# First full version of a masked cross-attention, output-projection and two-layer feed-forward block in raw Bass with hand-placed semaphores

A Trainium2 kernel in raw Bass, reviewed for correctness before it was run.

## The reference

~~~python
import numpy as np
import jax
import jax.numpy as jnp
def _softmax(x, axis=-1):
    return jax.nn.softmax(x, axis=axis)
def _gelu(x):
    return jax.nn.gelu(x, approximate=True)
def _silu(x):
    return jax.nn.silu(x)
def _sigmoid(x):
    return jax.nn.sigmoid(x)
def _layernorm(x, axis=-1, eps=1e-05):
    m = jnp.mean(x, axis=axis, keepdims=True)
    v = jnp.var(x, axis=axis, keepdims=True)
    return (x - m) / jnp.sqrt(v + eps)
def _scatter_add(tgt, idx, src, axis=0):
    return tgt.at[idx].add(src)
def _segment_sum(src, seg, n):
    return jax.ops.segment_sum(src, seg, n)
kernel_name = 'mk_rec_standalone_d1_rec_r8_6bdfae'
def setup_inputs(seed: int=0):
    np.random.seed(seed)
    _w = jnp.asarray
    def _rec_inputs():
        import jax
        import jax.numpy as jnp
        _rk = jax.random.key(seed)
        r_M = -0.00340659 + 1.00146 * jax.random.normal(jax.random.fold_in(_rk, 1), (512, 512), jnp.float32)
        r_mask = jax.random.bernoulli(jax.random.fold_in(_rk, 2), 0.8999, (1, 512, 6250))
        return (r_M, r_mask)
    r_M, r_mask = _rec_inputs()
    def _L0_rec_setup():
        import jax, jax.numpy as jnp
        import numpy as np
        HEADS = 8
        DIM_HEADS = 64
        LN_EPS = 1e-05
        def layer_norm(x):
            mu = jnp.mean(x, axis=-1, keepdims=True)
            var = jnp.var(x, axis=-1, keepdims=True)
            return (x - mu) / jnp.sqrt(var + LN_EPS)
        key = jax.random.key(seed)
        ks = jax.random.split(key, 12)
        e, n, M_dim, d = (256, 6250, 512, 256)
        inner = HEADS * DIM_HEADS
        s = lambda fan: 1.0 / np.sqrt(fan)
        return {'M': jax.random.normal(ks[0], (e, M_dim), jnp.float32), 'x': jax.random.normal(ks[1], (n, d), jnp.float32), 'mask': jax.random.bernoulli(ks[2], 0.9, (1, e, n)), 'Wq': jax.random.normal(ks[3], (inner, M_dim), jnp.float32) * s(M_dim), 'Wkv': jax.random.normal(ks[4], (2 * inner, d), jnp.float32) * s(d), 'bkv': jax.random.normal(ks[5], (2 * inner,), jnp.float32) * 0.01, 'Wo': jax.random.normal(ks[6], (M_dim, inner), jnp.float32) * s(inner), 'bo': jax.random.normal(ks[7], (M_dim,), jnp.float32) * 0.01, 'W1': jax.random.normal(ks[8], (4 * M_dim, M_dim), jnp.float32) * s(M_dim), 'b1': jax.random.normal(ks[9], (4 * M_dim,), jnp.float32) * 0.01, 'W2': jax.random.normal(ks[10], (M_dim, 4 * M_dim), jnp.float32) * s(4 * M_dim), 'b2': jax.random.normal(ks[11], (M_dim,), jnp.float32) * 0.01}
    _L0_rec_all = _L0_rec_setup()
    _L0_rec_in = {k: v for k, v in _L0_rec_all.items() if k in ('x', 'Wq', 'Wkv', 'bkv', 'Wo', 'bo', 'W1', 'b1', 'W2', 'b2')}
    del _L0_rec_all
    return {'r_M': r_M, 'r_mask': r_mask, 'L0_rec_x': _L0_rec_in['x'], 'L0_rec_Wq': _L0_rec_in['Wq'], 'L0_rec_Wkv': _L0_rec_in['Wkv'], 'L0_rec_bkv': _L0_rec_in['bkv'], 'L0_rec_Wo': _L0_rec_in['Wo'], 'L0_rec_bo': _L0_rec_in['bo'], 'L0_rec_W1': _L0_rec_in['W1'], 'L0_rec_b1': _L0_rec_in['b1'], 'L0_rec_W2': _L0_rec_in['W2'], 'L0_rec_b2': _L0_rec_in['b2']}
def reference(r_M, r_mask, L0_rec_x, L0_rec_Wq, L0_rec_Wkv, L0_rec_bkv, L0_rec_Wo, L0_rec_bo, L0_rec_W1, L0_rec_b1, L0_rec_W2, L0_rec_b2):
    import jax
    import jax.numpy as jnp
    def _L0_rec_ref(M, x, mask, Wq, Wkv, bkv, Wo, bo, W1, b1, W2, b2):
        import jax, jax.numpy as jnp
        import numpy as np
        HEADS = 8
        DIM_HEADS = 64
        LN_EPS = 1e-05
        def layer_norm(x):
            mu = jnp.mean(x, axis=-1, keepdims=True)
            var = jnp.var(x, axis=-1, keepdims=True)
            return (x - mu) / jnp.sqrt(var + LN_EPS)
        e, M_dim = M.shape
        h, dh = (HEADS, DIM_HEADS)
        q = (M @ Wq.T).reshape(e, h, dh).transpose(1, 0, 2)
        kv = x @ Wkv.T + bkv
        k, v = jnp.split(kv, 2, axis=-1)
        n = x.shape[0]
        k = k.reshape(n, h, dh).transpose(1, 0, 2)
        v = v.reshape(n, h, dh).transpose(1, 0, 2)
        sim = jnp.einsum('hid,hjd->hij', q, k) * dh ** (-0.5)
        sim = jnp.where(mask, sim, -1000000000.0)
        attn = jax.nn.softmax(sim, axis=-1)
        out = jnp.einsum('hij,hjd->hid', attn, v)
        out = out.transpose(1, 0, 2).reshape(e, h * dh)
        out = out @ Wo.T + bo
        m = layer_norm(out + M)
        ffn = jax.nn.relu(m @ W1.T + b1) @ W2.T + b2
        z = layer_norm(ffn + m)
        return z
    y = _L0_rec_ref(r_M, L0_rec_x, r_mask, L0_rec_Wq, L0_rec_Wkv, L0_rec_bkv, L0_rec_Wo, L0_rec_bo, L0_rec_W1, L0_rec_b1, L0_rec_W2, L0_rec_b2)
    return y
_drawn_inputs = setup_inputs
def setup_inputs(seed=0):
    import zlib
    import numpy as np
    out = dict(_drawn_inputs(seed))
    spreads = {}
    factors = {'L0_rec_bkv': 5.271, 'L0_rec_bo': 5.614, 'L0_rec_b1': 8.0, 'L0_rec_b2': 6.723}
    for name, (base, spread) in spreads.items():
        noise = np.random.default_rng([zlib.crc32(name.encode()), seed]).standard_normal(out[name].shape)
        drawn = base * np.exp(spread * noise) if base else spread * noise
        out[name] = jnp.asarray(drawn.astype(out[name].dtype))
    for name, factor in factors.items():
        out[name] = (out[name] * factor).astype(out[name].dtype)
    return out
~~~

## The kernel

A first version; none has passed the check yet.

The kernel computes the whole block in one launch. It walks 6250 keys in seven chunks of 896 with a running (online) softmax, and the middle five chunks run inside a hardware loop on each engine. Most projections, the scores and the feed-forward matmuls split fp32 into float32r high and low parts to keep near-fp32 accuracy. One static schedule drives PE, ACT, DVE and Pool in the same order, two PSUM slots are shared by scores, values and keys, and streamed feed-forward weights are double-buffered.

~~~python
from contextlib import ExitStack
import concourse.bass as bass
from concourse import mybir
from concourse.alu_op_type import AluOpType as ALU
ACT = mybir.ActivationFunctionType
F32 = mybir.dt.float32
F32R = mybir.dt.float32r
BF16 = mybir.dt.bfloat16
U8 = mybir.dt.uint8
P = 128
E = 512
N = 6250
D = 256
DM = 512
INNER = 512
HEADS = 8
DH = 64
FF = 2048
QT = E // P
PAIRS = HEADS // 2
U = 2 * QT
KT = 7
CHUNK = KT * P
CHUNKS = -(-N // CHUNK)
NPAD = CHUNKS * CHUNK
HALF = CHUNK // 2
TV = 2 * KT
FT = FF // P
DC = D // P
MC = DM // P
BIG = 2.0 ** 100
EPS = 1e-5
HALVES = [(half, to) for half in range(2) for to in range(2)]
SCALE = DH ** -0.5
TERMS = ((0, 0), (0, 1), (1, 0))
Q_SLOTS = PAIRS
V_SLOTS = -(-KT // 2)
PRE = Q_SLOTS + PAIRS
BODY = PAIRS * U + V_SLOTS + PAIRS
def chunk_schedule(first, last):
    out = []
    def weave(p, k, tv):
        out.extend([("S", p, 0), ("S", p, 1), ("E", p, 0)])
        if p >= 1:
            out.append(("Z", p - 1, 0))
        done = 2
        if p == 0:
            if not first:
                out.append(("C", -1, 0))
            for v in range(V_SLOTS):
                out.append(("V", 0, v))
                if v == 0 and not first:
                    out.extend([("F", -1, 0), ("A", -1, 0)])
                for _ in range(2):
                    if done < U:
                        out.extend([("S", p, done), ("E", p, done - 1)])
                        done += 1
        else:
            if p >= 2:
                out.append(("C", p - 2, 0))
            if p == 1 and not last:
                out.append(("X", 0, 0))
            out.extend([("T", tv, 0), ("T", tv, 1)])
            if p >= 2:
                out.extend([("F", p - 2, 0), ("A", p - 2, 0)])
            for n in range(TV):
                if n + 2 < TV:
                    out.append(("T", tv, n + 2))
                out.append(("W", tv, n))
                while done < U and (done - 1) * TV <= (n + 1) * (U - 1):
                    out.extend([("S", p, done), ("E", p, done - 1)])
                    done += 1
        while done < U:
            out.extend([("S", p, done), ("E", p, done - 1)])
            done += 1
        out.append(("E", p, U - 1))
    for p in range(PAIRS):
        weave(p, 0, p - 1)
    tail = PAIRS - 1
    if not last:
        out.extend([("K", 0, 0)])
    out.extend([("C", tail - 1, 0), ("Z", tail, 0)])
    if not last:
        out.extend([("K", 1, 0), ("K", 2, 0)])
    out.extend([("F", tail - 1, 0), ("A", tail - 1, 0)])
    if not last:
        out.extend([("K", 3, 0)])
    out.extend([("T", tail, 0), ("T", tail, 1)])
    for n in range(TV):
        if n + 2 < TV:
            out.append(("T", tail, n + 2))
        out.append(("W", tail, n))
    if last:
        out.extend([("C", tail, 0), ("F", tail, 0), ("A", tail, 0)])
    return out
def build(nc, x, mask, mt, mn, wq, wk, wv, bk, bv, wo, bo, w1, b1, w2, b2, out):
    with ExitStack() as ctx:
        def sb(name, shape, dt, where=ctx):
            return where.enter_context(nc.sbuf_tensor(name, shape, dt))
        def psum(name, shape):
            return ctx.enter_context(nc.psum_tensor(name, shape, F32))
        def sem(name):
            return ctx.enter_context(nc.semaphore(name))
        slot = psum("slot", [P, 2, 2, 512])
        tp = psum("tp", [P, 2, 512])
        outT = psum("outT", [P, 512])
        back = psum("back", [P, 512])
        ident = sb("ident", [P, P], F32)
        q2 = [sb("q2_hi", [P, HEADS, E], F32R), sb("q2_lo", [P, HEADS, E], F32R)]
        acc = sb("acc", [P, PAIRS, QT, P], F32)
        bk_sb = sb("bk_sb", [P, PAIRS], F32)
        bv_sb = sb("bv_sb", [P, PAIRS], F32)
        b1_sb = sb("b1_sb", [P, FT], F32)
        bo_sb = sb("bo_sb", [P, DM], F32)
        b2_sb = sb("b2_sb", [P, DM], F32)
        negmax_old = sb("negmax_old", [P, PAIRS, U], F32)
        negmax = sb("negmax", [P, PAIRS, U], F32)
        drop = sb("drop", [P, PAIRS, U], F32)
        alpha = sb("alpha", [P, PAIRS, U], F32)
        psumrow = sb("psumrow", [P, PAIRS, U], F32)
        total = sb("total", [P, PAIRS, U], F32)
        inv = sb("inv", [P, PAIRS, U], F32)
        att = ctx.enter_context(ExitStack())
        wk2 = [sb("wk_hi", [P, DC, INNER], F32R, att), sb("wk_lo", [P, DC, INNER], F32R, att)]
        wv2 = [sb("wv_hi", [P, DC, INNER], F32R, att), sb("wv_lo", [P, DC, INNER], F32R, att)]
        x_raw = sb("x_raw", [P, DC, CHUNK], F32, att)
        x2 = [sb("x_hi", [P, DC, CHUNK], F32R, att), sb("x_lo", [P, DC, CHUNK], F32R, att)]
        kst = sb("kst", [P, HEADS, CHUNK], F32R, att)
        val = sb("val", [P, KT, INNER], F32, att)
        mask_raw = sb("mask_raw", [P, QT, CHUNK], U8, att)
        lower = sb("lower", [P, QT, CHUNK], BF16, att)
        pT = sb("pT", [P, 4, E], F32, att)
        outT_sb = sb("outT_sb", [P, E], F32, att)
        pro = att.enter_context(ExitStack())
        prob = sb("prob", [P, 2, U, CHUNK], F32, pro)
        pro.close()
        pre = att.enter_context(ExitStack())
        mt_raw = sb("mt_raw", [P, MC, E], F32, pre)
        wq_raw = sb("wq_raw", [P, MC, INNER], F32, pre)
        mt2 = [sb("mt_hi", [P, MC, E], F32R, pre), sb("mt_lo", [P, MC, E], F32R, pre)]
        wq2 = [sb("wq_hi", [P, MC, INNER], F32R, pre), sb("wq_lo", [P, MC, INNER], F32R, pre)]
        wk_raw = sb("wk_raw", [P, DC, INNER], F32, pre)
        wv_raw = sb("wv_raw", [P, DC, INNER], F32, pre)
        pre.close()
        att.close()
        ao2 = [sb("ao_hi", [P, PAIRS, E], F32R), sb("ao_lo", [P, PAIRS, E], F32R)]
        wo_raw = sb("wo_raw", [P, PAIRS, DM], F32)
        wo2 = [sb("wo_hi", [P, PAIRS, DM], F32R), sb("wo_lo", [P, PAIRS, DM], F32R)]
        m_res = sb("m_res", [P, QT, DM], F32)
        norm = sb("norm", [P, QT, DM], F32)
        stats = sb("stats", [P, QT, 6], F32)
        meanvar = sb("meanvar", [P, QT, 2], F32)
        var_eps = sb("var_eps", [P, QT], F32)
        minus_half = sb("minus_half", [P, 1], F32)
        rstd = sb("rstd", [P, QT], F32)
        mT2 = [sb("mT_hi", [P, MC, E], F32R), sb("mT_lo", [P, MC, E], F32R)]
        w1_raw = sb("w1_raw", [P, 2, MC, P], F32)
        w12 = [sb("w1_hi", [P, 2, MC, P], F32R), sb("w1_lo", [P, 2, MC, P], F32R)]
        w2_raw = sb("w2_raw", [P, 2, DM], F32)
        w22 = [sb("w2_hi", [P, 2, DM], F32R), sb("w2_lo", [P, 2, DM], F32R)]
        hid = sb("hid", [P, 2, E], F32)
        hid2 = [sb("hid_hi", [P, 2, E], F32R), sb("hid_lo", [P, 2, E], F32R)]
        mt_in, wq_in, wk_in, wv_in = sem("mt_in"), sem("wq_in"), sem("wk_in"), sem("wv_in")
        x_in, mask_in, bias_in = sem("x_in"), sem("mask_in"), sem("bias_in")
        wo_in, mres_in, w1_in, w2_in = sem("wo_in"), sem("mres_in"), sem("w1_in"), sem("w2_in")
        out_done = sem("out_done")
        zeroed, ident_ready = sem("zeroed"), sem("ident_ready")
        mt_hi, wq_hi, wk_hi, wv_hi = sem("mt_hi_s"), sem("wq_hi_s"), sem("wk_hi_s"), sem("wv_hi_s")
        mt_lo, wq_lo, wk_lo, wv_lo = sem("mt_lo_s"), sem("wq_lo_s"), sem("wk_lo_s"), sem("wv_lo_s")
        xhi_ready, xlo_ready = sem("xhi_ready"), sem("xlo_ready")
        filled = [sem("filled0"), sem("filled1")]
        drained = [sem("drained0"), sem("drained1")]
        qhi_done, khi_done = sem("qhi_done"), sem("khi_done")
        lower_ready = sem("lower_ready")
        exp_done = sem("exp_done")
        tp_filled = [sem("tp_filled0"), sem("tp_filled1")]
        tp_copied = [sem("tp_copied0"), sem("tp_copied1")]
        pv_done = sem("pv_done")
        outT_copied, back_filled = sem("outT_copied"), sem("back_filled")
        acc_scaled, acc_added = sem("acc_scaled"), sem("acc_added")
        drop_ready, alpha_ready = sem("drop_ready"), sem("alpha_ready")
        total_scaled, stats_kept = sem("total_scaled"), sem("stats_kept")
        inv_ready, norm_ready = sem("inv_ready"), sem("norm_ready")
        aoT_filled, aohi, aolo = sem("aoT_filled"), sem("aohi_s"), sem("aolo_s")
        wohi, wolo, mres_ready = sem("wohi_s"), sem("wolo_s"), sem("mres_ready")
        proj_done, m_ready, ln_step, mres2 = sem("proj_done"), sem("m_ready"), sem("ln_step"), sem("mres2")
        mT_filled, mThi, mTlo = sem("mT_filled"), sem("mThi_s"), sem("mTlo_s")
        w1hi, w1lo, w2hi, w2lo = sem("w1hi_s"), sem("w1lo_s"), sem("w2hi_s"), sem("w2lo_s")
        hid_filled, hidhi, hid_f32, hidlo = sem("hid_filled"), sem("hidhi_s"), sem("hid_f32"), sem("hidlo_s")
        half_ready, var_kept = sem("half_ready"), sem("var_kept")
        var_ready, rstd_ready = sem("var_ready"), sem("rstd_ready")
        down_done, z_ready = sem("down_done"), sem("z_ready")
        def in_register(eng, value):
            return value if isinstance(value, int) else eng.snap(value)
        def rows(half):
            return slice(DH * half, DH * half + DH)
        def slot_use(c, i):
            g = PRE + i
            return g % 2, c * (BODY // 2) + g // 2
        def slot_plan(sched):
            plan, i = {}, 0
            for step in sched:
                if step[0] in "SVK":
                    plan[step] = i
                    i += 1
            return plan
        def pair_no(c, p):
            return c * PAIRS + p
        def chunks(eng, body):
            body(0, chunk_schedule(True, False))
            mid = chunk_schedule(False, False)
            with eng.Fori(1, CHUNKS - 1) as c:
                body(c, mid)
            body(CHUNKS - 1, chunk_schedule(False, True))
        def hidden_tiles(eng, body):
            for j in range(2):
                body(0, j)
            with eng.Fori(2, FT - 3, 2) as i:
                for j in range(2):
                    body(i, j)
            for j in range(2):
                body(FT - 2, j)
        def per_head(stat, p):
            v = stat[:, p, :].rearrange("p (h t) -> p t h", h=2)
            return v.unsqueeze(3).to_broadcast([P, QT, 2, DH])
        def by_head(t):
            return t.rearrange("p t (h d) -> p t h d", h=2)
        block = ctx.enter_context(nc.Block())
        @block.sync
        def _(sp):
            sp.dma_start(mt_raw[:], mt).then_inc(mt_in, 16)
            sp.dma_start(wq_raw[:], wq).then_inc(wq_in, 16)
            sp.dma_start(wk_raw[:], wk).then_inc(wk_in, 16)
            sp.dma_start(x_raw[:], x[0]).then_inc(x_in, 16)
            sp.dma_start(mask_raw[:], mask[0]).then_inc(mask_in, 16)
            sp.dma_start(bk_sb[:], bk).then_inc(bias_in, 16)
            sp.dma_start(wv_raw[:], wv).then_inc(wv_in, 16)
            sp.dma_start(bv_sb[:], bv).then_inc(bias_in, 16)
            sp.dma_start(b1_sb[:], b1).then_inc(bias_in, 16)
            sp.dma_start(bo_sb[:], bo.to_broadcast([P, DM])).then_inc(bias_in, 16)
            sp.dma_start(b2_sb[:], b2.to_broadcast([P, DM])).then_inc(bias_in, 16)
            with sp.Fori(1, CHUNKS) as c:
                sp.wait_ge(xhi_ready, c)
                sp.wait_ge(xlo_ready, c)
                sp.wait_ge(lower_ready, c * QT)
                sp.dma_start(x_raw[:], x[bass.ds(c, 1)].rearrange("a p k n -> (a p) k n")).then_inc(x_in, 16)
                sp.dma_start(mask_raw[:], mask[bass.ds(c, 1)].rearrange("a p k n -> (a p) k n")).then_inc(mask_in, 16)
            sp.wait_ge(stats_kept, 2 * CHUNKS * PAIRS)
            sp.wait_ge(acc_added, CHUNKS * PAIRS)
            sp.dma_start(wo_raw[:], wo).then_inc(wo_in, 16)
            sp.dma_start(m_res[:], mn).then_inc(mres_in, 16)
            for j in range(2):
                sp.dma_start(w1_raw[:, j], w1[j]).then_inc(w1_in, 16)
                sp.dma_start(w2_raw[:, j], w2[j]).then_inc(w2_in, 16)
            with sp.Fori(2, FT - 1, 2) as i:
                for j in range(2):
                    for taken in (w1hi, w1lo, w2hi, w2lo):
                        sp.wait_ge(taken, i - 1 + j)
                    sp.dma_start(w1_raw[:, j], w1[bass.ds(i + j, 1)].rearrange("a p k n -> (a p) k n")).then_inc(w1_in, 16)
                    sp.dma_start(w2_raw[:, j], w2[bass.ds(i + j, 1)].rearrange("a p n -> (a p) n")).then_inc(w2_in, 16)
            for t in range(QT):
                sp.wait_ge(z_ready, t + 1)
                sp.dma_start(out[t], norm[:, t]).then_inc(out_done, 16)
            sp.wait_ge(out_done, 16 * QT)
        @block.gpsimd
        def _(pool):
            nc.gpsimd.memset(ident[:], 0.0).then_inc(zeroed, 1)
            nc.gpsimd.memset(total[:], 0.0)
            nc.gpsimd.memset(acc[:], 0.0)
            nc.gpsimd.memset(negmax_old[:], 3e38).then_inc(zeroed, 1)
            pool.wait_ge(zeroed, 2)
            nc.gpsimd.affine_select(out=ident[:], in_=ident[:], compare_op=ALU.not_equal, fill=1.0, base=0,
                                    pattern=[[-1, P]], channel_multiplier=1).then_inc(ident_ready, 1)
            def lower_tile(t):
                nc.gpsimd.tensor_scalar(lower[:, t], mask_raw[:, t], -1.0, -BIG, ALU.add, ALU.mult).then_inc(lower_ready, 1)
            pool.wait_ge(x_in, 16)
            pool.wait_ge(xhi_ready, 1)
            nc.gpsimd.tensor_tensor(x2[1][:], x_raw[:], x2[0][:], ALU.subtract).then_inc(xlo_ready, 1)
            pool.wait_ge(mask_in, 16)
            for t in range(QT):
                lower_tile(t)
            pool.wait_ge(wv_hi, 1)
            nc.gpsimd.tensor_tensor(wv2[1][:], wv_raw[:], wv2[0][:], ALU.subtract).then_inc(wv_lo, 1)
            def body(c, sched):
                plan = slot_plan(sched)
                if isinstance(c, int) and c == CHUNKS - 1:
                    pool.wait_ge(lower_ready, CHUNKS * QT)
                    nc.gpsimd.memset(lower[:, :, N - c * CHUNK:], 2 * BIG).then_inc(lower_ready, 1)
                for step in sched:
                    kind, p, i = step
                    if kind == "Z":
                        n = pair_no(c, p)
                        pool.wait_ge(exp_done, n * U + U)
                        nc.gpsimd.tensor_tensor(drop[:, p], negmax[:, p], negmax_old[:, p], ALU.subtract).then_inc(drop_ready, 1)
                        read = in_register(pool, n + 1)
                        pool.wait_ge(zeroed, 2)
                        pool.wait_ge(drop_ready, read)
                        nc.gpsimd.tensor_copy(negmax_old[:, p], negmax[:, p]).then_inc(stats_kept, 1)
                        pool.wait_ge(alpha_ready, n + 1)
                        nc.gpsimd.tensor_tensor(total[:, p], total[:, p], alpha[:, p], ALU.mult).then_inc(total_scaled, 1)
                        pool.wait_ge(total_scaled, n + 1)
                        nc.gpsimd.tensor_tensor(total[:, p], total[:, p], psumrow[:, p], ALU.add).then_inc(stats_kept, 1)
                        if not isinstance(c, int) or c > 0:
                            pool.wait_ge(acc_added, n - PAIRS + 1)
                        nc.gpsimd.tensor_tensor(by_head(acc[:, p]), by_head(acc[:, p]), per_head(alpha, p), ALU.mult).then_inc(acc_scaled, 1)
                    if kind == "X":
                        j, before = slot_use(c, plan[("V", 0, V_SLOTS - 1)])
                        pool.wait_ge(filled[j], before + 1)
                        pool.wait_ge(xhi_ready, c + 2)
                        nc.gpsimd.tensor_tensor(x2[1][:], x_raw[:], x2[0][:], ALU.subtract).then_inc(xlo_ready, 1)
                    if kind == "K" and p == 0:
                        pool.wait_ge(mask_in, 16 * (c + 2))
                        for t in range(QT):
                            j, before = slot_use(c, plan[("S", PAIRS - 1, QT + t)])
                            read = in_register(pool, before + 1)
                            pool.wait_ge(zeroed, 2)
                            pool.wait_ge(drained[j], read)
                            lower_tile(t)
            chunks(pool, body)
            pool.wait_ge(wohi, 1)
            nc.gpsimd.tensor_tensor(wo2[1][:], wo_raw[:], wo2[0][:], ALU.subtract).then_inc(wolo, 1)
            pool.wait_ge(mres_in, 16)
            pool.wait_ge(bias_in, 16 * 5)
            nc.gpsimd.tensor_tensor(m_res[:], m_res[:], bo_sb[:].unsqueeze(1).to_broadcast([P, QT, DM]), ALU.add).then_inc(mres_ready, 1)
            def hidden_lo(i, j):
                pool.wait_ge(hidhi, i + j + 1)
                pool.wait_ge(hid_f32, i + j + 1)
                nc.gpsimd.tensor_tensor(hid2[1][:, j], hid[:, j], hid2[0][:, j], ALU.subtract).then_inc(hidlo, 1)
            def inv_deviation(t, before):
                pool.wait_ge(var_ready, before + t + 1)
                nc.gpsimd.tensor_scalar(var_eps[:, t:t + 1], meanvar[:, t, 1:2], EPS, None, ALU.add).then_inc(var_kept, 1)
                pool.wait_ge(var_kept, before + t + 1)
                nc.gpsimd.tensor_tensor(rstd[:, t:t + 1], var_eps[:, t:t + 1], minus_half[:], ALU.pow).then_inc(rstd_ready, 1)
            nc.gpsimd.memset(minus_half[:], -0.5).then_inc(half_ready, 1)
            pool.wait_ge(half_ready, 1)
            for t in range(QT):
                inv_deviation(t, 0)
            for t in range(QT):
                pool.wait_ge(m_ready, t + 1)
                nc.gpsimd.tensor_tensor(m_res[:, t], norm[:, t], b2_sb[:], ALU.add).then_inc(mres2, 1)
            hidden_tiles(pool, hidden_lo)
            for t in range(QT):
                inv_deviation(t, QT)
        @block.scalar
        def _(act):
            act.wait_ge(mt_in, 16)
            nc.scalar.copy(mt2[0][:], mt_raw[:]).then_inc(mt_hi, 1)
            act.wait_ge(wq_in, 16)
            nc.scalar.copy(wq2[0][:], wq_raw[:]).then_inc(wq_hi, 1)
            act.wait_ge(x_in, 16)
            nc.scalar.copy(x2[0][:], x_raw[:]).then_inc(xhi_ready, 1)
            act.wait_ge(wk_in, 16)
            nc.scalar.copy(wk2[0][:], wk_raw[:]).then_inc(wk_hi, 1)
            act.wait_ge(wv_in, 16)
            nc.scalar.copy(wv2[0][:], wv_raw[:]).then_inc(wv_hi, 1)
            for p in range(PAIRS):
                act.wait_ge(filled[p % 2], p // 2 + 1)
                for half, to in HALVES:
                    last = nc.scalar.activation(q2[0][rows(to), 2 * p + half], slot[rows(half), p % 2, 0], ACT.Identity, scale=-SCALE)
                last.then_inc(qhi_done, 1)
            act.wait_ge(bias_in, 16 * 5)
            def keys_hi(p, j):
                for half in range(2):
                    last = nc.scalar.activation(kst[rows(half), 2 * p + half].rearrange("p (b n) -> p b n", b=2),
                                                slot[rows(half), j, :, :HALF], ACT.Identity, bias=bk_sb[rows(half), p:p + 1])
                last.then_inc(khi_done, 1)
            for p in range(PAIRS):
                g = Q_SLOTS + p
                act.wait_ge(filled[g % 2], g // 2 + 1)
                keys_hi(p, g % 2)
            def body(c, sched):
                plan = slot_plan(sched)
                for step in sched:
                    kind, p, i = step
                    if kind == "E":
                        j, before = slot_use(c, plan[("S", p, i)])
                        act.wait_ge(drained[j], before + 1)
                        unit = prob[:, p % 2, i]
                        nc.scalar.activation(unit, unit, ACT.Exp, bias=negmax[:, p, i:i + 1], scale=-1.0,
                                             accum_out=psumrow[:, p, i:i + 1]).then_inc(exp_done, 1)
                    if kind == "V":
                        j, before = slot_use(c, plan[step])
                        n = min(2, KT - 2 * i)
                        act.wait_ge(filled[j], before + 1)
                        nc.scalar.copy(val[:, 2 * i:2 * i + n], slot[:, j, :n]).then_inc(drained[j], 1)
                    if kind == "K":
                        j, before = slot_use(c, plan[step])
                        act.wait_ge(filled[j], before + 1)
                        keys_hi(p, j)
                    if kind == "T" and i % 2 == 0:
                        n = pair_no(c, p) * TV + i
                        act.wait_ge(tp_filled[0], pair_no(c, p) * KT + i // 2 + 1)
                        if not isinstance(n, int) or n >= 4:
                            act.wait_ge(pv_done, n - 3)
                        nc.scalar.copy(pT[:, (p * TV + i) % 4], tp[:, 0]).then_inc(tp_copied[0], 1)
                    if kind == "C":
                        n = pair_no(c, p)
                        act.wait_ge(pv_done, (n + 1) * TV)
                        if not isinstance(n, int) or n >= 1:
                            act.wait_ge(back_filled, n)
                        nc.scalar.copy(outT_sb[:], outT[:]).then_inc(outT_copied, 1)
                    if kind == "Z":
                        act.wait_ge(drop_ready, pair_no(c, p) + 1)
                        nc.scalar.activation(alpha[:, p], drop[:, p], ACT.Exp).then_inc(alpha_ready, 1)
                    if kind == "X":
                        j, before = slot_use(c, plan[("V", 0, V_SLOTS - 1)])
                        act.wait_ge(filled[j], before + 1)
                        act.wait_ge(x_in, 16 * (c + 2))
                        nc.scalar.copy(x2[0][:], x_raw[:]).then_inc(xhi_ready, 1)
            chunks(act, body)
            act.wait_ge(wo_in, 16)
            nc.scalar.copy(wo2[0][:], wo_raw[:]).then_inc(wohi, 1)
            def up_weights_hi(n, j):
                act.wait_ge(w1_in, 16 * (n + 1))
                nc.scalar.copy(w12[0][:, j], w1_raw[:, j]).then_inc(w1hi, 1)
            def down_weights_hi(n, j):
                act.wait_ge(w2_in, 16 * (n + 1))
                nc.scalar.copy(w22[0][:, j], w2_raw[:, j]).then_inc(w2hi, 1)
            for p in range(PAIRS):
                act.wait_ge(aoT_filled, p + 1)
                nc.scalar.activation(ao2[0][:, p], tp[:, p % 2], ACT.Identity, bias=bv_sb[:, p:p + 1]).then_inc(aohi, 1)
            up_weights_hi(0, 0)
            up_weights_hi(1, 1)
            down_weights_hi(0, 0)
            for k in range(MC):
                act.wait_ge(mT_filled, k + 1)
                nc.scalar.copy(mT2[0][:, k], tp[:, k % 2]).then_inc(mThi, 1)
            def hidden_hi(i, j):
                n = i + j
                act.wait_ge(hid_filled, n + 1)
                nc.scalar.activation(hid2[0][:, j], tp[:, j], ACT.Relu, bias=b1_sb[:, bass.ds(n, 1)]).then_inc(hidhi, 1)
                if not isinstance(n, int) or n + 2 < FT:
                    up_weights_hi(n + 2, j)
                if not isinstance(n, int) or n + 1 < FT:
                    if not isinstance(n, int) or n > 0:
                        act.wait_ge(down_done, n)
                    down_weights_hi(n + 1, 1 - j)
            hidden_tiles(act, hidden_hi)
        @block.vector
        def _(dve):
            dve.wait_ge(mt_hi, 1)
            nc.vector.tensor_tensor(mt2[1][:], mt_raw[:], mt2[0][:], ALU.subtract).then_inc(mt_lo, 1)
            dve.wait_ge(wq_hi, 1)
            nc.vector.tensor_tensor(wq2[1][:], wq_raw[:], wq2[0][:], ALU.subtract).then_inc(wq_lo, 1)
            dve.wait_ge(wk_hi, 1)
            nc.vector.tensor_tensor(wk2[1][:], wk_raw[:], wk2[0][:], ALU.subtract).then_inc(wk_lo, 1)
            for p in range(PAIRS):
                dve.wait_ge(qhi_done, p + 1)
                for half, to in HALVES:
                    last = nc.vector.scalar_tensor_tensor(out=q2[1][rows(to), 2 * p + half], in0=slot[rows(half), p % 2, 0],
                                                          scalar=-SCALE, in1=q2[0][rows(half), 2 * p + half],
                                                          op0=ALU.mult, op1=ALU.subtract)
                last.then_inc(drained[p % 2], 1)
            dve.wait_ge(bias_in, 16 * 5)
            def keys_lo(p, j, before):
                for half in range(2):
                    last = nc.vector.scalar_tensor_tensor(
                        out=kst[rows(1 - half), 2 * p + half].rearrange("p (b n) -> p b n", b=2),
                        in0=slot[rows(half), j, :, :HALF], scalar=bk_sb[rows(half), p:p + 1],
                        in1=kst[rows(half), 2 * p + half].rearrange("p (b n) -> p b n", b=2), op0=ALU.add, op1=ALU.subtract)
                last.then_inc(drained[j], 1)
            for p in range(PAIRS):
                g = Q_SLOTS + p
                dve.wait_ge(khi_done, p + 1)
                keys_lo(p, g % 2, 0)
            dve.wait_ge(zeroed, 2)
            def body(c, sched):
                plan = slot_plan(sched)
                for step in sched:
                    kind, p, i = step
                    if kind == "S":
                        j, before = slot_use(c, plan[step])
                        t = i % QT
                        if isinstance(c, int) and c == CHUNKS - 1:
                            if p == 0 and i == 0:
                                dve.wait_ge(lower_ready, CHUNKS * QT + 1)
                        elif p == 0 and i < QT:
                            dve.wait_ge(lower_ready, c * QT + t + 1)
                        if i == 0 and (not isinstance(c, int) or c > 0):
                            dve.wait_ge(stats_kept, 2 * (pair_no(c, p) - PAIRS + 1))
                        written = in_register(dve, before + 1)
                        dve.wait_ge(zeroed, 2)
                        dve.wait_ge(filled[j], written)
                        nc.vector.tensor_tensor_reduce(
                            out=prob[:, p % 2, i].rearrange("p (b n) -> p b n", b=2),
                            in0=slot[:, j, :, :HALF], in1=lower[:, t].rearrange("p (b n) -> p b n", b=2),
                            scale=1.0, scalar=negmax_old[:, p, i:i + 1], op0=ALU.add, op1=ALU.min,
                            accum_out=negmax[:, p, i:i + 1]).then_inc(drained[j], 1)
                    if kind == "K":
                        j, before = slot_use(c, plan[step])
                        dve.wait_ge(khi_done, (c + 1) * PAIRS + p + 1)
                        keys_lo(p, j, before)
                    if kind == "T" and i % 2 == 1:
                        n = pair_no(c, p) * TV + i
                        dve.wait_ge(tp_filled[1], pair_no(c, p) * KT + i // 2 + 1)
                        if not isinstance(n, int) or n >= 4:
                            dve.wait_ge(pv_done, n - 3)
                        nc.vector.tensor_copy(pT[:, (p * TV + i) % 4], tp[:, 1]).then_inc(tp_copied[1], 1)
                    if kind == "A":
                        n = pair_no(c, p)
                        dve.wait_ge(acc_scaled, n + 1)
                        dve.wait_ge(back_filled, n + 1)
                        own = acc[:, p % PAIRS].rearrange("p t n -> p (t n)")
                        nc.vector.tensor_tensor(own, own, back[:], ALU.add).then_inc(acc_added, 1)
            chunks(dve, body)
            dve.wait_ge(stats_kept, 2 * CHUNKS * PAIRS)
            dve.wait_ge(acc_added, CHUNKS * PAIRS)
            nc.vector.reciprocal(inv[:], total[:]).then_inc(inv_ready, 1)
            dve.wait_ge(inv_ready, 1)
            for p in range(PAIRS):
                nc.vector.tensor_tensor(by_head(acc[:, p]), by_head(acc[:, p]), per_head(inv, p), ALU.mult).then_inc(norm_ready, 1)
            for p in range(PAIRS):
                dve.wait_ge(aohi, p + 1)
                nc.vector.scalar_tensor_tensor(out=ao2[1][:, p], in0=tp[:, p % 2], scalar=bv_sb[:, p:p + 1], in1=ao2[0][:, p],
                                               op0=ALU.add, op1=ALU.subtract).then_inc(aolo, 1)
            def layer_norm(t, src, count):
                nc.vector.tensor_tensor(norm[:, t], src, m_res[:, t], ALU.add).then_inc(ln_step, 1)
                dve.wait_ge(ln_step, count + 1)
                nc.vector.bn_stats(stats[:, t], norm[:, t]).then_inc(ln_step, 1)
                dve.wait_ge(ln_step, count + 2)
                nc.vector.bn_aggr(meanvar[:, t], stats[:, t]).then_inc(var_ready, 1)
            def layer_scale(t, before, done):
                dve.wait_ge(rstd_ready, before + t + 1)
                nc.vector.tensor_scalar(norm[:, t], norm[:, t], meanvar[:, t, 0:1], rstd[:, t:t + 1],
                                        ALU.subtract, ALU.mult).then_inc(done, 1)
            def up_weights_lo(n, j):
                dve.wait_ge(w1hi, n + 1)
                nc.vector.tensor_tensor(w12[1][:, j], w1_raw[:, j], w12[0][:, j], ALU.subtract).then_inc(w1lo, 1)
            def down_weights_lo(n, j):
                dve.wait_ge(w2hi, n + 1)
                nc.vector.tensor_tensor(w22[1][:, j], w2_raw[:, j], w22[0][:, j], ALU.subtract).then_inc(w2lo, 1)
            dve.wait_ge(mres_ready, 1)
            for t in range(QT):
                dve.wait_ge(proj_done, t + 1)
                layer_norm(t, slot[:, t // 2, t % 2], 2 * t)
                if t >= 1:
                    layer_scale(t - 1, 0, m_ready)
            layer_scale(QT - 1, 0, m_ready)
            up_weights_lo(0, 0)
            up_weights_lo(1, 1)
            down_weights_lo(0, 0)
            for k in range(MC):
                dve.wait_ge(mThi, k + 1)
                nc.vector.tensor_tensor(mT2[1][:, k], tp[:, k % 2], mT2[0][:, k], ALU.subtract).then_inc(mTlo, 1)
            def hidden_f32(i, j):
                n = i + j
                dve.wait_ge(hid_filled, n + 1)
                if not isinstance(n, int) or n >= 2:
                    dve.wait_ge(hidlo, n - 1)
                nc.vector.tensor_scalar(hid[:, j], tp[:, j], b1_sb[:, bass.ds(n, 1)], 0.0, ALU.add, ALU.max).then_inc(hid_f32, 1)
                if not isinstance(n, int) or n + 2 < FT:
                    up_weights_lo(n + 2, j)
                if not isinstance(n, int) or n + 1 < FT:
                    down_weights_lo(n + 1, 1 - j)
            hidden_tiles(dve, hidden_f32)
            dve.wait_ge(mres2, QT)
            for t in range(QT):
                dve.wait_ge(down_done, FT)
                layer_norm(t, slot[:, t // 2, t % 2], 2 * (QT + t))
                if t >= 1:
                    layer_scale(t - 1, QT, z_ready)
            layer_scale(QT - 1, QT, z_ready)
        @block.tensor
        def _(pe):
            def products(dst, stationary, moving, terms):
                for n, (a, b, k) in enumerate(terms):
                    last = nc.tensor.matmul(dst, stationary(a, k), moving(b, k), start=(n == 0), stop=(n == len(terms) - 1))
                return last
            def split(width):
                return [(a, b, k) for a, b in TERMS for k in range(width)]
            pe.wait_ge(mt_hi, 1)
            pe.wait_ge(wq_hi, 1)
            pe.wait_ge(mt_lo, 1)
            pe.wait_ge(wq_lo, 1)
            for p in range(PAIRS):
                if p >= 2:
                    pe.wait_ge(drained[p % 2], p // 2)
                products(slot[:, p % 2, 0], lambda a, k: wq2[a][:, k, P * p:P * p + P],
                         lambda b, k: mt2[b][:, k], split(MC)).then_inc(filled[p % 2], 1)
            def keys(p, j):
                for b in range(2):
                    last = products(slot[:, j, b, :HALF], lambda a, k: wk2[a][:, k, P * p:P * p + P],
                                    lambda m, k: x2[m][:, k, b * HALF:b * HALF + HALF], split(DC))
                return last
            pe.wait_ge(wk_hi, 1)
            pe.wait_ge(wk_lo, 1)
            pe.wait_ge(xhi_ready, 1)
            pe.wait_ge(xlo_ready, 1)
            for p in range(PAIRS):
                g = Q_SLOTS + p
                pe.wait_ge(drained[g % 2], g // 2)
                keys(p, g % 2).then_inc(filled[g % 2], 1)
            pe.wait_ge(wv_hi, 1)
            pe.wait_ge(wv_lo, 1)
            pe.wait_ge(ident_ready, 1)
            def body(c, sched):
                plan = slot_plan(sched)
                for step in sched:
                    kind, p, i = step
                    if step in plan:
                        j, before = slot_use(c, plan[step])
                        pe.wait_ge(drained[j], before)
                    if kind == "S":
                        h, t = 2 * p + i // QT, i % QT
                        for part in range(2):
                            for b in range(2):
                                last = nc.tensor.matmul(slot[:, j, b, :HALF], q2[part][:, h, P * t:P * t + P],
                                                        kst[:, h, b * HALF:b * HALF + HALF], start=(part == 0), stop=(part == 1))
                        last.then_inc(filled[j], 1)
                    if kind == "V":
                        for n in range(min(2, KT - 2 * i)):
                            kt = 2 * i + n
                            last = products(slot[:, j, n], lambda a, k: x2[a][:, k, P * kt:P * kt + P],
                                            lambda m, k: wv2[m][:, k], split(DC))
                        last.then_inc(filled[j], 1)
                    if kind == "K":
                        if p == 0:
                            pe.wait_ge(xhi_ready, c + 2)
                            pe.wait_ge(xlo_ready, c + 2)
                        keys(p, j).then_inc(filled[j], 1)
                    if kind == "T":
                        h, kt = i // KT, i % KT
                        if kt == 0:
                            pe.wait_ge(exp_done, pair_no(c, p) * U + QT * (h + 1))
                        if not isinstance(c, int) or pair_no(c, p) > 0 or i >= 2:
                            pe.wait_ge(tp_copied[i % 2], pair_no(c, p) * KT + i // 2)
                        for t in range(QT):
                            last = nc.tensor.transpose(tp[:, i % 2, P * t:P * t + P],
                                                       prob[:, p % 2, h * QT + t, P * kt:P * kt + P], ident[:])
                        last.then_inc(tp_filled[i % 2], 1)
                    if kind == "W":
                        h, kt = i // KT, i % KT
                        if i == 0:
                            if p == 0:
                                for v in (V_SLOTS - 2, V_SLOTS - 1):
                                    vj, v_before = slot_use(c, plan[("V", 0, v)])
                                    pe.wait_ge(drained[vj], v_before + 1)
                            if not isinstance(c, int) or pair_no(c, p) > 0:
                                pe.wait_ge(outT_copied, pair_no(c, p))
                        pe.wait_ge(tp_copied[i % 2], pair_no(c, p) * KT + i // 2 + 1)
                        nc.tensor.matmul(outT[DH * h:DH * h + DH], val[:, kt, P * p + DH * h:P * p + DH * h + DH],
                                         pT[:, (p * TV + i) % 4], start=(kt == 0), stop=(kt == KT - 1)).then_inc(pv_done, 1)
                    if kind == "F":
                        n = pair_no(c, p)
                        pe.wait_ge(outT_copied, n + 1)
                        if not isinstance(n, int) or n >= 1:
                            pe.wait_ge(acc_added, n)
                        for t in range(QT):
                            last = nc.tensor.transpose(back[:, P * t:P * t + P], outT_sb[:, P * t:P * t + P], ident[:])
                        last.then_inc(back_filled, 1)
            chunks(pe, body)
            for p in range(PAIRS):
                pe.wait_ge(norm_ready, p + 1)
                if p >= 2:
                    pe.wait_ge(aolo, p - 1)
                for t in range(QT):
                    last = nc.tensor.transpose(tp[:, p % 2, P * t:P * t + P], acc[:, p, t], ident[:])
                last.then_inc(aoT_filled, 1)
            pe.wait_ge(wohi, 1)
            pe.wait_ge(wolo, 1)
            pe.wait_ge(aolo, PAIRS)
            for t in range(QT):
                products(slot[:, t // 2, t % 2], lambda a, k: ao2[a][:, k, P * t:P * t + P],
                         lambda b, k: wo2[b][:, k], split(PAIRS)).then_inc(proj_done, 1)
            pe.wait_ge(m_ready, QT)
            for k in range(MC):
                if k >= 2:
                    pe.wait_ge(mTlo, k - 1)
                for t in range(QT):
                    last = nc.tensor.transpose(tp[:, k % 2, P * t:P * t + P], norm[:, t, P * k:P * k + P], ident[:])
                last.then_inc(mT_filled, 1)
            def up(n, j):
                pe.wait_ge(w1lo, n + 1)
                if not isinstance(n, int) or n >= 2:
                    pe.wait_ge(hidhi, n - 1)
                    pe.wait_ge(hid_f32, n - 1)
                products(tp[:, j], lambda a, k: w12[a][:, j, k], lambda b, k: mT2[b][:, k], split(MC)).then_inc(hid_filled, 1)
            def down(n, j, first, last_one):
                pe.wait_ge(w2lo, n + 1)
                pe.wait_ge(hidlo, n + 1)
                for t in range(QT):
                    for i, (a, b) in enumerate(TERMS):
                        last = nc.tensor.matmul(slot[:, t // 2, t % 2], hid2[a][:, j, P * t:P * t + P], w22[b][:, j],
                                                start=first and i == 0, stop=last_one and i == len(TERMS) - 1)
                last.then_inc(down_done, 1)
            pe.wait_ge(mTlo, MC)
            up(0, 0)
            up(1, 1)
            down(0, 0, True, False)
            with pe.Fori(2, FT - 1, 2) as i:
                up(i, 0)
                down(i - 1, 1, False, False)
                up(i + 1, 1)
                down(i, 0, False, False)
            down(FT - 1, 1, False, True)
def layouts(a):
    import numpy as np
    x = np.zeros((NPAD, D), np.float32)
    x[:N] = a["L0_rec_x"]
    mask = np.zeros((E, NPAD), bool)
    mask[:, :N] = a["r_mask"].reshape(E, N)
    m = a["r_M"]
    wkv = a["L0_rec_Wkv"]
    bkv = a["L0_rec_bkv"]
    def rows(w, k):
        return w.T.reshape(k, P, -1).transpose(1, 0, 2)
    return {
        "x": x.reshape(CHUNKS, CHUNK, DC, P).transpose(0, 3, 2, 1),
        "mask": mask.reshape(QT, P, CHUNKS, CHUNK).transpose(2, 1, 0, 3),
        "mt": rows(m, MC),
        "mn": m.reshape(QT, P, DM).transpose(1, 0, 2),
        "wq": rows(a["L0_rec_Wq"], MC),
        "wk": rows(wkv[:INNER], DC),
        "wv": rows(wkv[INNER:], DC),
        "bk": bkv[:INNER].reshape(PAIRS, P).T,
        "bv": bkv[INNER:].reshape(PAIRS, P).T,
        "wo": rows(a["L0_rec_Wo"], PAIRS),
        "bo": a["L0_rec_bo"].reshape(1, DM),
        "w1": a["L0_rec_W1"].reshape(FT, P, MC, P).transpose(0, 3, 2, 1),
        "b1": a["L0_rec_b1"].reshape(FT, P).T,
        "w2": a["L0_rec_W2"].T.reshape(FT, P, DM),
        "b2": a["L0_rec_b2"].reshape(1, DM),
    }
def kernel(**inputs):
    import numpy as np
    import concourse.bacc as bacc
    from concourse.bass_utils import run_bass_kernel_spmd
    arrays = {f"in_{k}": np.ascontiguousarray(v) for k, v in layouts({k: np.asarray(v) for k, v in inputs.items()}).items()}
    nc = bacc.Bacc("TRN2", target_bir_lowering=False, num_devices=1)
    aps = {k[3:]: nc.dram_tensor(k, v.shape, mybir.dt.from_np(v.dtype), kind="ExternalInput").ap() for k, v in arrays.items()}
    out = nc.dram_tensor("out_z", (QT, P, DM), F32, kind="ExternalOutput").ap()
    build(nc, **aps, out=out)
    r = run_bass_kernel_spmd(nc, [arrays], core_ids=[0])
    return r.results[0]["out_z"].reshape(E, DM)
~~~

## The check

The check is the build for the chip, then a run in the instruction-level simulator with its race detector on. The run must end, and the outputs must be finite and agree with the reference within bounds. The ways it can end:

A. it passes
B. a data race: two accesses to the same memory (SBUF, PSUM or DRAM) that nothing orders, a PSUM bank conflict among them
C. a semaphore race: a wait that different increments can meet, or an increment or clear that is not ordered with a wait and can change what the wait sees
D. deadlock or hang: instructions wait on each other for ever, whether the build finds the cycle, the simulator stops, or the run times out
E. NaN or inf turns up in an output or on the way
F. wrong values: finite, but they differ from the reference by more than the check allows
G. a read of memory that was never written or still holds another tile's data, or an access out of bounds
H. the build refuses the kernel: no space, an operand or instruction that the hardware rules do not allow, or a check of the builder such as low-precision accumulation
I. the chip stops the program with an error

## The review, before the run

**Space.** Persistent tiles take about 46.5 KB per partition, the attention group 101,888 B and `prob` 57,344 B. The total is about 205.8 KB, under the roughly 208 KiB usable. The `pre` group is also 57,344 B and overlays `prob` exactly. PSUM is 4+2+1+1 = 8 banks.

**Overlays.** The first write of `prob` waits `filled[j]`. PE reaches that fill only after `wv_lo`, `wk_lo`, `mt_lo` and `wq_lo`, so every reader of `pre` is finished. The feed-forward DMAs wait `stats_kept` 56 and `acc_added` 28, and those cover all four compute engines through the last C, F and A steps. Safe.

**Slots.** There are 8 prologue uses and 40 per chunk (32 S, 4 V, 4 K), so `slot_use` advances 20 per parity per chunk. ACT and DVE both increment `drained[j]`. PE refills slot j only after `drained[j] >= before`, so those increments are strictly ordered. Safe.

**Attention hand-offs.**
- `pT` index `(p*TV+i)%4` matches the global count because 56 is a multiple of 4, and `pv_done >= n-3` protects reuse.
- `tp_filled` and `tp_copied` count 7 per parity per pair.
- `val` is rewritten only after C(-1) waits for every W of the previous chunk.
- `kst` is rewritten after the K fill, which PE issues after all S steps.
- `negmax`, `psumrow` and `total` are protected by `stats_kept >= 2*(n-3)`.
- `lower` waits for the last S of each tile. The padding memset makes 29, and DVE waits for 29.
- Every wait refers to an earlier or the same schedule step, so no cycle was found.

**Numerics and layouts.** Scores are negated, a min is kept, and `drop = negmax - negmax_old` gives exp(old max − new max). The 3e38 seed gives alpha 0. Padding at 2·BIG vanishes. `bv` is added after normalisation, which is valid. Head, tile and weight layouts agree with the reference.

**Builder risk.** The bool mask through `from_np`, `ALU.pow` in a Pool `tensor_tensor`, and an AP initial value in `tensor_tensor_reduce` cannot be confirmed from the code.

**Feed-forward weight loads: least trusted.** SP issues `sp.dma_start(w1_raw[:, j], w1[j]).then_inc(w1_in, 16)` for j = 0 and 1 with no wait between them, and does the same for `w2_in`. ACT then runs `act.wait_ge(w1_in, 16 * (n + 1))`, which for n = 0 is 16 while 32 is on its way.

Tile 1's DMA alone can meet that wait, or parts of both can. Nothing then orders the write of `w1_raw[:, 0]` before ACT's copy. The Trainium skill's page "DMA: Bandwidth & Descriptors" says DMA completion is not FIFO per issuing engine and asks for one semaphore per in-flight slot.

The loop repeats the fault. DMA 2 needs only tile 0 to have been consumed, so DMAs 0 and 2 together can meet the wait of 32 meant for tile 1. Elsewhere the file avoids this: `bias_in` is always awaited at its full 80, the prologue weights have separate semaphores, and `x_in` and `mask_in` have one DMA in flight.

**Second doubtful place.** `hidden_hi` on ACT and `hidden_f32` on DVE both wait `hid_filled >= n + 1` and both read `tp[:, j]`. Nothing orders the two reads. The skill's page "PSUM — Partial Sum Buffer" counts two engines reading one bank and quadrant as a collision. The Q, K, ao and mT stages are ordered by `qhi_done`, `khi_done`, `aohi` and `mThi`; this stage is not. It runs later than the first `w1_in` wait.

**Rest of the feed-forward.** The Fori trips cover n = 2..13 on ACT, DVE and Pool, and 2..15 on SP and PE. `hid2` reuse is covered because `up(n)` follows `down(n-2)` on PE. The `down` accumulators sit in four separate banks with one start each. Layer-norm counts match.

Chances: A 0.12, B 0.25, C 0.45, D 0.03, E 0.01, F 0.03, G 0.02, H 0.08, I 0.01.

Forecast: C.

## The result

The version failed with a semaphore race.

~~~text
SemaphoreRace: Activation (I-1244) waits for semaphore $109 w1_in >= 16, which can be met by SP (I-87) (incremented it to 16) and also by SP (I-89) (incremented it to 32): on hardware the wait may pass after either.
~~~

## The repair

A later version passed the same check. Against the failing version:

~~~diff
--- before.py
+++ after.py
@@ -162,7 +162,8 @@
         hid2 = [sb("hid_hi", [P, 2, E], F32R), sb("hid_lo", [P, 2, E], F32R)]
         mt_in, wq_in, wk_in, wv_in = sem("mt_in"), sem("wq_in"), sem("wk_in"), sem("wv_in")
         x_in, mask_in, bias_in = sem("x_in"), sem("mask_in"), sem("bias_in")
-        wo_in, mres_in, w1_in, w2_in = sem("wo_in"), sem("mres_in"), sem("w1_in"), sem("w2_in")
+        wo_in, mres_in = sem("wo_in"), sem("mres_in")
+        w1_in, w2_in = [sem("w1_in0"), sem("w1_in1")], [sem("w2_in0"), sem("w2_in1")]
         out_done = sem("out_done")
         zeroed, ident_ready = sem("zeroed"), sem("ident_ready")
         mt_hi, wq_hi, wk_hi, wv_hi = sem("mt_hi_s"), sem("wq_hi_s"), sem("wk_hi_s"), sem("wv_hi_s")
@@ -191,7 +192,7 @@
         var_ready, rstd_ready = sem("var_ready"), sem("rstd_ready")
         down_done, z_ready = sem("down_done"), sem("z_ready")
         def in_register(eng, value):
-            return value if isinstance(value, int) else eng.snap(value)
+            return value if isinstance(value, int) else eng.to_reg(value)
         def rows(half):
             return slice(DH * half, DH * half + DH)
         def slot_use(c, i):
@@ -240,6 +241,7 @@
             sp.dma_start(bo_sb[:], bo.to_broadcast([P, DM])).then_inc(bias_in, 16)
             sp.dma_start(b2_sb[:], b2.to_broadcast([P, DM])).then_inc(bias_in, 16)
             with sp.Fori(1, CHUNKS) as c:
+                sp.wait_ge(mt_in, 16)
                 sp.wait_ge(xhi_ready, c)
                 sp.wait_ge(xlo_ready, c)
                 sp.wait_ge(lower_ready, c * QT)
@@ -250,14 +252,14 @@
             sp.dma_start(wo_raw[:], wo).then_inc(wo_in, 16)
             sp.dma_start(m_res[:], mn).then_inc(mres_in, 16)
             for j in range(2):
-                sp.dma_start(w1_raw[:, j], w1[j]).then_inc(w1_in, 16)
-                sp.dma_start(w2_raw[:, j], w2[j]).then_inc(w2_in, 16)
+                sp.dma_start(w1_raw[:, j], w1[j]).then_inc(w1_in[j], 16)
+                sp.dma_start(w2_raw[:, j], w2[j]).then_inc(w2_in[j], 16)
             with sp.Fori(2, FT - 1, 2) as i:
                 for j in range(2):
                     for taken in (w1hi, w1lo, w2hi, w2lo):
                         sp.wait_ge(taken, i - 1 + j)
-                    sp.dma_start(w1_raw[:, j], w1[bass.ds(i + j, 1)].rearrange("a p k n -> (a p) k n")).then_inc(w1_in, 16)
-                    sp.dma_start(w2_raw[:, j], w2[bass.ds(i + j, 1)].rearrange("a p n -> (a p) n")).then_inc(w2_in, 16)
+                    sp.dma_start(w1_raw[:, j], w1[bass.ds(i + j, 1)].rearrange("a p k n -> (a p) k n")).then_inc(w1_in[j], 16)
+                    sp.dma_start(w2_raw[:, j], w2[bass.ds(i + j, 1)].rearrange("a p n -> (a p) n")).then_inc(w2_in[j], 16)
             for t in range(QT):
                 sp.wait_ge(z_ready, t + 1)
                 sp.dma_start(out[t], norm[:, t]).then_inc(out_done, 16)
@@ -324,7 +326,6 @@
             nc.gpsimd.tensor_tensor(m_res[:], m_res[:], bo_sb[:].unsqueeze(1).to_broadcast([P, QT, DM]), ALU.add).then_inc(mres_ready, 1)
             def hidden_lo(i, j):
                 pool.wait_ge(hidhi, i + j + 1)
-                pool.wait_ge(hid_f32, i + j + 1)
                 nc.gpsimd.tensor_tensor(hid2[1][:, j], hid[:, j], hid2[0][:, j], ALU.subtract).then_inc(hidlo, 1)
             def inv_deviation(t, before):
                 pool.wait_ge(var_ready, before + t + 1)
@@ -411,10 +412,10 @@
             act.wait_ge(wo_in, 16)
             nc.scalar.copy(wo2[0][:], wo_raw[:]).then_inc(wohi, 1)
             def up_weights_hi(n, j):
-                act.wait_ge(w1_in, 16 * (n + 1))
+                act.wait_ge(w1_in[j], (n - j) * 8 + 16)
                 nc.scalar.copy(w12[0][:, j], w1_raw[:, j]).then_inc(w1hi, 1)
             def down_weights_hi(n, j):
-                act.wait_ge(w2_in, 16 * (n + 1))
+                act.wait_ge(w2_in[j], (n - j) * 8 + 16)
                 nc.scalar.copy(w22[0][:, j], w2_raw[:, j]).then_inc(w2hi, 1)
             for p in range(PAIRS):
                 act.wait_ge(aoT_filled, p + 1)
@@ -425,17 +426,19 @@
             for k in range(MC):
                 act.wait_ge(mT_filled, k + 1)
                 nc.scalar.copy(mT2[0][:, k], tp[:, k % 2]).then_inc(mThi, 1)
-            def hidden_hi(i, j):
+            def hidden_f32(i, j):
                 n = i + j
                 act.wait_ge(hid_filled, n + 1)
-                nc.scalar.activation(hid2[0][:, j], tp[:, j], ACT.Relu, bias=b1_sb[:, bass.ds(n, 1)]).then_inc(hidhi, 1)
+                if not isinstance(n, int) or n >= 2:
+                    act.wait_ge(hidlo, n - 1)
+                nc.scalar.activation(hid[:, j], tp[:, j], ACT.Relu, bias=b1_sb[:, bass.ds(n, 1)]).then_inc(hid_f32, 1)
                 if not isinstance(n, int) or n + 2 < FT:
                     up_weights_hi(n + 2, j)
                 if not isinstance(n, int) or n + 1 < FT:
                     if not isinstance(n, int) or n > 0:
                         act.wait_ge(down_done, n)
                     down_weights_hi(n + 1, 1 - j)
-            hidden_tiles(act, hidden_hi)
+            hidden_tiles(act, hidden_f32)
         @block.vector
         def _(dve):
             dve.wait_ge(mt_hi, 1)
@@ -471,15 +474,18 @@
                     if kind == "S":
                         j, before = slot_use(c, plan[step])
                         t = i % QT
-                        if isinstance(c, int) and c == CHUNKS - 1:
-                            if p == 0 and i == 0:
-                                dve.wait_ge(lower_ready, CHUNKS * QT + 1)
-                        elif p == 0 and i < QT:
-                            dve.wait_ge(lower_ready, c * QT + t + 1)
+                        final = isinstance(c, int) and c == CHUNKS - 1
+                        written = in_register(dve, before + 1)
+                        masks = taken = None
+                        if p == 0 and (i == 0 if final else i < QT):
+                            masks = in_register(dve, CHUNKS * QT + 1 if final else c * QT + t + 1)
                         if i == 0 and (not isinstance(c, int) or c > 0):
-                            dve.wait_ge(stats_kept, 2 * (pair_no(c, p) - PAIRS + 1))
-                        written = in_register(dve, before + 1)
+                            taken = in_register(dve, 2 * (pair_no(c, p) - PAIRS + 1))
                         dve.wait_ge(zeroed, 2)
+                        if masks is not None:
+                            dve.wait_ge(lower_ready, masks)
+                        if taken is not None:
+                            dve.wait_ge(stats_kept, taken)
                         dve.wait_ge(filled[j], written)
                         nc.vector.tensor_tensor_reduce(
                             out=prob[:, p % 2, i].rearrange("p (b n) -> p b n", b=2),
@@ -542,17 +548,15 @@
             for k in range(MC):
                 dve.wait_ge(mThi, k + 1)
                 nc.vector.tensor_tensor(mT2[1][:, k], tp[:, k % 2], mT2[0][:, k], ALU.subtract).then_inc(mTlo, 1)
-            def hidden_f32(i, j):
+            def hidden_hi(i, j):
                 n = i + j
-                dve.wait_ge(hid_filled, n + 1)
-                if not isinstance(n, int) or n >= 2:
-                    dve.wait_ge(hidlo, n - 1)
-                nc.vector.tensor_scalar(hid[:, j], tp[:, j], b1_sb[:, bass.ds(n, 1)], 0.0, ALU.add, ALU.max).then_inc(hid_f32, 1)
+                dve.wait_ge(hid_f32, n + 1)
+                nc.vector.tensor_copy(hid2[0][:, j], hid[:, j]).then_inc(hidhi, 1)
                 if not isinstance(n, int) or n + 2 < FT:
                     up_weights_lo(n + 2, j)
                 if not isinstance(n, int) or n + 1 < FT:
                     down_weights_lo(n + 1, 1 - j)
-            hidden_tiles(dve, hidden_f32)
+            hidden_tiles(dve, hidden_hi)
             dve.wait_ge(mres2, QT)
             for t in range(QT):
                 dve.wait_ge(down_done, FT)
@@ -672,7 +676,6 @@
             def up(n, j):
                 pe.wait_ge(w1lo, n + 1)
                 if not isinstance(n, int) or n >= 2:
-                    pe.wait_ge(hidhi, n - 1)
                     pe.wait_ge(hid_f32, n - 1)
                 products(tp[:, j], lambda a, k: w12[a][:, j, k], lambda b, k: mT2[b][:, k], split(MC)).then_inc(hid_filled, 1)
             def down(n, j, first, last_one):
~~~

## Which parts matter

Each of these was run through the same check:

- only the part of the repair at lines 545 to 675 (from `def hidden_f32(i, j):`) of the failing version: failed with a semaphore race, as before
- the repair without its part at lines 545 to 675 (from `def hidden_f32(i, j):`) of the failing version: failed with a data race ("PsumBankConflict: PSUM bank conflict (core 0): Activation READ(tp) and the earlier DVE READ(tp) both use PSUM bank 4, partitions 0-31, and nothing orders them: the earlier instruction is DVE instruction #780 and engine Activation is only synchronized with DVE instructions through #779. Two engines may not access one 2048-byte PSUM bank within the same 32-partition quadrant at the same time, reads included and whether or not their bytes overlap (here partitions 0-127 on DVE and 0-127 on Activation): the bank is one single-ported RAM per partition and the ")

## Why

**The fault.** SP loads the first two feed-forward weight tiles with no wait between them:

`for j in range(2):`
`    sp.dma_start(w1_raw[:, j], w1[j]).then_inc(w1_in, 16)`

Both loads raise the single semaphore `w1_in`. ACT's first use is `up_weights_hi(0, 0)`, which runs `act.wait_ge(w1_in, 16 * (n + 1))`. With n = 0 the threshold is 16, and no other w1 tile gives that value.

When ACT stands at that wait, 32 increments may be on the way, 16 from each tile. Tile 0's DMA can supply the 16, tile 1's DMA can supply them, or parts of both can. With parts of both, `w1_raw[:, 0]` need not have landed.

The message names exactly two increments, to 16 and to 32. The count fits. The third w1 load waits for `sp.wait_ge(taken, i - 1 + j)` with i = 2 and j = 0, that is `w1hi >= 1`, and ACT raises `w1hi` only after the wait in question. So no third increment can compete.

For `w1_in` the loop does not repeat the fault, because SP also waits for `w2hi >= 1`, and ACT raises that in `down_weights_hi(0, 0)`, after `up_weights_hi(1, 1)` has waited for both w1 tiles. The run stopped at the first wait, so no run shows this.

**What removes it.** The repair makes `w1_in` and `w2_in` lists of two semaphores, one per buffer half. SP increments `w1_in[j]` or `w2_in[j]`, and ACT waits for `(n - j) * 8 + 16`. Since n is j plus an even number, the threshold is 16 for a half's first tile, 32 for its second, and so on.

The existing waits on `w1hi`, `w1lo`, `w2hi` and `w2lo` let SP refill a half only after ACT and DVE have read it. Each semaphore then has at most one load in flight, and each threshold is met by one load alone. This cures the order; it does not merely silence the check.

**What the runs of parts show.** The part at lines 545 to 675 (the DVE hidden stage and PE's `up`), applied alone, still gave a semaphore race, so it does not touch this fault. The repair without that part no longer stopped at the semaphore race. It failed with a PSUM bank conflict between ACT and DVE reads of `tp`. The semaphore cure therefore lies in the remaining lines, and among those only the split touches `w1_in`.

**A second, separate fault.** In the failing version, `hidden_hi` on ACT and `hidden_f32` on DVE both read `tp[:, j]` after `hid_filled >= n + 1`, and no wait orders one read after the other (DVE's wait on `hidlo` concerns an earlier tile). `slot` takes four banks, so bank 4 is `tp[:, 0]`. The mixed version that showed the conflict has a changed ACT stage, but the two reads and their `hid_filled` waits are the same.

The repair lets ACT alone read `tp` and write `hid`. DVE then makes the high part from `hid` after `hid_f32`, and Pool waits for `hidhi`, which now follows `hid_f32`. PE waits for `hid_f32` and no longer for `hidhi` before refilling `tp`. This needs the ACT and DVE changes together.

**Not settled.** No run isolates `to_reg` for `snap`, the added `sp.wait_ge(mt_in, 16)` in SP's chunk loop, or the reordered waits in DVE's S step. By the code, none of them touches `w1_in`, and whether the check needs them is open. The split together with the ACT, DVE, Pool and PE hidden-stage changes, without these three, was not run.

## On a chip

Yes, it can do harm: the Trainium skill's page "DMA: Bandwidth & Descriptors" says that a DMA's engines finish independently, that completion is not FIFO per issuing engine, and that two in-flight DMAs on one semaphore were seen on trn2 to leave stale data in the words read first. Here ACT could copy stale bytes of `w1_raw[:, 0]` and give wrong feed-forward results without an error. No chip run of this kernel is shown.

## The review in hindsight

The review chose the right letter and named the right semaphore. The deciding step was the count at ACT's first wait: "for n = 0 is 16 while 32 is on its way". It compared the threshold with everything SP may have issued by then, rather than with the load the wait was meant for. It then set the place against `bias_in`, awaited at its full 80, and `x_in`, with one load in flight, which showed why those shared semaphores are sound and this one is not.

It also found the second fault, the unordered ACT and DVE reads of `tp[:, j]`. A partial run later reported that pair of reads as a PSUM bank conflict. Choosing C over B rested on program order: `up_weights_hi(0, 0)` stands before the hidden stage on ACT, so "It runs later than the first `w1_in` wait". The result agreed.

The builder doubts it left open (the bool mask, `ALU.pow`, the AP initial value) did not stop the build, since the run reached the race check. One side claim is too wide by the code: the loop does not repeat the fault for `w1_in`, since ACT passes the w1 wait for tile n + 1 before it raises `w2hi` for tile n, and SP waits for that `w2hi` before it loads tile n + 2.

## What to carry to other kernels

For every wait on a DMA semaphore, add up all increments, landed or in flight, that may have been issued before the wait passes; if the threshold is below that sum and no wait orders the loads one after the other, the wait alone does not say which load has landed. Give double-buffered loads that can be in flight together and are awaited one at a time one semaphore per buffer, with the refill ordered after the buffer's last reader. When two engines derive high and low parts from one PSUM tile, order their reads or let one engine read the bank and pass the value on through SBUF. A first report can hide a second fault, so re-check the neighbouring stage after the cure.
